# A change to a kernel

A Trainium2 kernel in raw Bass. Each change is traced through the code before it is run; then its result is given, and at the end why.

## The inputs

From the reference program:

~~~python
kernel_name = 'mk_seq_preln_d1_jaxref_r8_167e5a'
~~~

The reference program's inputs, by name, type and shape:

~~~text
L0_attn_x: float32 [2, 1024, 128]
L0_attn_Wq: float32 [128, 128]
L0_attn_bq: float32 [128]
L0_attn_Wk: float32 [128, 128]
L0_attn_bk: float32 [128]
L0_attn_Wv: float32 [128, 128]
L0_attn_bv: float32 [128]
L0_attn_Wo: float32 [128, 128]
L0_attn_bo: float32 [128]
L0_attn_rel_emb: float32 [32, 16]
L0_ffn_router_w: float32 [8, 128]
L0_ffn_router_b: float32 [8]
L0_ffn_w1: float32 [8, 128, 512]
L0_ffn_b1: float32 [8, 512]
L0_ffn_w2: float32 [8, 512, 128]
L0_ffn_b2: float32 [8, 128]
L0_ffn_gamma: float32 [128]
L0_ffn_beta: float32 [128]
~~~

## The kernel

This version passes the check below. Parts that the changes do not touch are left out, as marked.

~~~python
from contextlib import ExitStack
import numpy as np
import concourse.bass as bass
from concourse import mybir
F32 = mybir.dt.float32
BF16 = mybir.dt.bfloat16
FP16 = mybir.dt.float16
ALU = mybir.AluOpType
ACT = mybir.ActivationFunctionType
AX = mybir.AxisListType
B, N, D, H, HD = 2, 1024, 128, 16, 8
F = 512
NBUCKET, MAXDIST = 32, 128
SCALE = float(HD) ** -0.5
EPS = 1e-5
TILES = B * N // 128
TPB = N // 128
HG = 4
GPB = H // HG
G = B * GPB
NPART = 3
HP = HG // 2
KS = (NPART * 2 + 1) * HD
MROW = KS
KST = MROW + 2
IC = 512
NEG = -1.0e30
BSC = 64.0
LSC = 2048.0
MASK16 = -60000.0
BW = 384
NEARU = 240
XC = BW // 128
STEPS = [(ic, jb) for ic in range(N // IC) for jb in range(4 * (ic + 1))]
NSTEP = len(STEPS)
FIRST_STEP = {ic: STEPS.index((ic, 0)) for ic in range(N // IC)}
def step_cols(ic, jb):
    off = max(0, jb * 128 - ic * IC)
    return off, IC - off
# ... lines 40 to 58 left out
NU = len(UNITS)
NSM = 3
JOBS = list(range(NU))
SPLIT = {SPLIT0: 0, NU - 2: 1}
assert NU % NSM == 0
NEAR0, NEAR1 = 176, 240
def near_cols(ic, jb):
    i0 = ic * IC + step_cols(ic, jb)[0]
    out = []
    for c, n in enumerate((NEAR0, NEAR1)):
        end = min(jb * 128 + n, (ic + 1) * IC)
        if end > i0:
            out.append((c, i0 - jb * 128 + 64 - 64 * c, end - i0))
    return out
def order_of(g):
    ks = list(range(NU - 1))
    if g == 0:
        ks.remove(M0)
        ks.insert(M0_FIRST, M0)
    return ks
def stream():
    out = []
    for g in range(G):
        for k in order_of(g):
            if g and k == M1_BEFORE:
                out.append((g - 1, NU - 1))
            out.append((g, k))
    return out + [(G - 1, NU - 1)]
# ... lines 87 to 89 left out
STREAM = stream()
POS = {gk: n for n, gk in enumerate(STREAM)}
def side(k):
    return UNITS[k][2][0] % 2
def alone(jobs):
    return [(own, [k]) for own, k in jobs]
UNITS_AT = {
# ... lines 97 to 104 left out
RECIP_AFTER = (6, 14, 22, 30)
# ... lines 106 to 126 left out
WITHIN = [("y", 0), ("t", 0), ("h0", 0), ("y", 1), ("h1", 0), ("t", 1), ("h2", 0), ("h3", 0),
          ("h0", 1), ("h1", 1)]
WITHIN_AT = {1: 0, 4: 1, 5: 2, 6: 4, 8: 5, 9: 6, 10: 8, 11: 9}
AFTER = [("y", 2), ("o", 0), ("h2", 1), ("h3", 1), ("t", 2), ("o", 1), ("h0", 2), ("h1", 2), ("h2", 2),
         ("y", 3), ("h3", 2), ("o", 2), ("t", 3)] + [(f"h{f}", 3) for f in range(4)] + [("o", 3)]
TASKS2 = WITHIN + AFTER
BANKS2 = [4 + i % 2 for i in range(len(WITHIN))] + [i % 8 for i in range(len(AFTER))]
LAST_BANK = BANKS2[-1]
assert LAST_BANK == 1
def tasks_at(s):
    if s not in WITHIN_AT:
        return range(0)
    later = [v for k, v in WITHIN_AT.items() if k > s]
    return range(WITHIN_AT[s], min(later) if later else len(WITHIN))
def last_on_bank(n):
    return next((m for m in range(n - 1, -1, -1) if BANKS2[m] == BANKS2[n]), None)
def wait_apart(eng, semaphore, value):
    if not isinstance(value, int):
        value = eng.to_reg(value)
        eng.wait_ge(semaphore, 1)
    eng.wait_ge(semaphore, value)
def build(nc, x, early, late, vectors, table, out):
    ctx = ExitStack()
    with ctx:
        def sb(name, shape, dt=F32):
            return ctx.enter_context(nc.sbuf_tensor(name, shape, dt))
        def sem(name):
            return ctx.enter_context(nc.semaphore(name))
        X = sb("X", [128, TILES, D])
        XN = sb("XN", [128, TILES, D])
        xnT = sb("xnT", [128, B, N])
        QS = sb("QS", [128, B, 2, NPART, N], BF16)
        QA = sb("QA", [128, 2, 2, HP, IC], BF16)
        KA = sb("KA", [128, 2, 2, HP, IC], BF16)
        TT = sb("TT", [128, GPB, HG, NEARU], FP16)
        NBH = sb("NBH", [128, H, 256], BF16)
        VG = sb("VG", [128, TPB, G, HG, 2 * HD])
        PT = sb("PT", [128, 3, HG, IC])
        OT = sb("OT", [128, G, N])
        FM = sb("FM", [128, TPB, HG, 3])
        NM = sb("NM", [128, 2, 16])
        MC = sb("MC", [128, 2, 4, 2, 2, HP], BF16)
        mrow = sb("mrow", [8, 2, IC], BF16)
        junk = sb("junk", [128, NSM, HG, 256], BF16)
        eps = sb("eps", [128, 1])
# ... lines 172 to 174 left out
        warm = sb("warm", [128, 1])
        tmp4 = sb("tmp4", [128, TILES])
# ... lines 177 to 191 left out
        st6 = sb("st6", [128, TILES, 6])
        mv = sb("mv", [128, TILES, 2])
        sd = sb("sd", [128, TILES])
        rs = sb("rs", [128, TILES])
        U = sb("U", [128, 2, IC])
        Z = sb("Z", [128, 2, IC])
# ... lines 198 to 200 left out
        T2 = [work[:, 8 * IC:9 * IC], work[:, 9 * IC:10 * IC]] + [
            OT[:, 0:1, c * IC:(c + 1) * IC].rearrange("p o n -> p (o n)") for c in range(2)]
# ... lines 203 to 205 left out
        def hidden(c, f):
            if c % 2 == 0:
                return hid[0][:, f * IC:(f + 1) * IC]
            return hid[1 + f // 2][:, (f % 2) * IC:(f % 2 + 1) * IC]
        R = [PT[:, 1, :, :], OT[:, 4:6, :].rearrange("p g (c n) -> p (g c) n", n=IC)]
        TL = OT[:, 6:8, :].rearrange("p g n -> p (g n)").bitcast(FP16)[:, 0:NEARU * H]
        rev = PT[:, 0, :, :].rearrange("p h n -> p (h n)").bitcast(BF16)
        NUM, DEN = XN, xnT
        ps = ctx.enter_context(nc.psum_tensor("ps", [128, 8, 512], F32))
        ST = ps[:, 0:4, :].rearrange("p (b h) n -> p b h n", b=2)
        SM = ps[:, 4:4 + NSM, :]
        OV = ps[:, 7, :]
        qk_d = nc.dram_tensor("qk_scratch", (2, 2, 2 * G, NPART * HD, HP * IC), BF16, kind="Internal")
        f16_d = nc.dram_tensor("f16_scratch", (2, BW, H), FP16, kind="Internal")
        fr_d = nc.dram_tensor("fr_scratch", (BW, H), BF16, kind="Internal")
# ... lines 221 to 261 left out
        s_warm = sem("s_warm")
# ... lines 263 to 270 left out
        s_ov = sem("s_ov")
        s_g = [sem(f"s_g{i}") for i in range(4)]
        s_rc = sem("s_rc")
        s_d2 = sem("s_d2")
        e_at = sem("e_at")
        e_pe = {k: sem("e_pe_" + k) for k in ("y", "t", "h", "o")}
        e_x1 = sem("e_x1")
        e_v2 = sem("e_v2"); e_r2 = sem("e_r2")
        e_t = sem("e_t")
        e_tTs = sem("e_tTs")
        e_hs = sem("e_hs")
        e_tb = sem("e_tb"); e_xb = sem("e_xb")
        e_z = sem("e_z")
        e_v3 = sem("e_v3"); e_r3 = sem("e_r3")
        e_sc = sem("e_sc")
        e_u = sem("e_u")
        s_p2 = sem("s_p2")
        e_out = [sem(f"e_out{i}") for i in range(2)]
        block = ctx.enter_context(nc.Block())
        LOADED_Q, LOADED_K = 16 * 6, 16 * 4
        STORED_Q, STORED_K = 16 * HP, 16 * NPART
        LINE = HP * IC
        TILE = NPART * HD * LINE
        SIDE = 2 * G * TILE
        def load_q(eng, g, p, c):
            at = 2 * c * SIDE + 2 * g * TILE
            for e in range(2):
                for u in range(2):
                    r0 = 64 * e + 24 * u
                    eng.dma_start(QA[r0:r0 + 24, p, c, :, :].rearrange("r h n -> r (h n)"),
                                  bass.AP(qk_d, at + e * TILE, [[LINE, NPART * HD], [1, LINE]])
                                  ).then_inc(s_ldqk[p][c], 16)
            for e in range(2):
                eng.dma_start(QA[64 * e + 48:64 * e + KS, p, c, :, :].rearrange("r h n -> r (h n)"),
                              bass.AP(qk_d, at + e * TILE, [[NPART * LINE, HD], [1, LINE]])
                              ).then_inc(s_ldqk[p][c], 16)
        def load_k(eng, g, p, c, done=s_ldqk):
            at = (2 * c + 1) * SIDE + 2 * g * TILE
            for e in range(2):
                eng.dma_start(KA[64 * e:64 * e + 48, p, c, :, :].rearrange("r h n -> r (h n)"),
                              bass.AP(qk_d, at + e * TILE, [[LINE, 2 * HD], [0, NPART], [1, LINE]])
                              ).then_inc(done[p][c], 16)
            for e in range(2):
                eng.dma_start(KA[64 * e + 48:64 * e + KS, p, c, :, :].rearrange("r h n -> r (h n)"),
                              bass.AP(qk_d, at + e * TILE + 2 * HD * LINE, [[LINE, HD], [1, LINE]])
                              ).then_inc(done[p][c], 16)
        def store_rows(eng, b, c, hp, g0, g1, done):
            at = 2 * c * SIDE + b * 2 * GPB * TILE + 2 * g0 * TILE + hp * IC
            eng.dma_start(bass.AP(qk_d, at, [[NPART * LINE, 16 * (g1 - g0)], [LINE, NPART], [1, IC]]),
                          QS[64 * hp + 16 * g0:64 * hp + 16 * g1, b, 0, :, c * IC:(c + 1) * IC]).then_inc(done, 16)
        def store_keys(eng, b, c, a, g0, g1, done):
            at = (2 * c + 1) * SIDE + b * 2 * GPB * TILE + 2 * g0 * TILE + a * HD * LINE
            eng.dma_start(bass.AP(qk_d, at, [[TILE, 2 * (g1 - g0)], [IC, HD * HP], [1, IC]]),
                          QS[32 * g0:32 * g1, b, 1, a, c * IC:(c + 1) * IC]).then_inc(done, 16)
        def move_row(eng, e, p, half, done):
            r0 = 64 * e + MROW
            eng.dma_start(QA[r0:r0 + 2, p, half, :, :], mrow[4 * e:4 * e + 4, half, :]).then_inc(done, 16)
        @block.sync
        def _(sp):
            xv = x.rearrange("b (t p) d -> p (b t) d", p=128)
            for k in range(2 * B):
                sp.dma_start(X[:, 4 * k:4 * k + 4, :], xv[:, 4 * k:4 * k + 4, :]).then_inc(s_x[k], 16)
            sp.dma_start(rows[:, :, :], bass.AP(vectors.tensor, 0, [[0, 128], [D, 5], [1, D]])).then_inc(s_rows, 16)
            def store(b, c, qk, g0=0):
                if (b, c, qk) != (0, 0, 0):
                    sp.wait_ge(s_q3[b][qk], c + 1 if b or qk else c)
                for i in range(HP if qk == 0 else NPART):
                    (store_rows if qk == 0 else store_keys)(sp, b, c, i, g0, GPB, s_qst[b][c][qk])
            def move_m(p, half, g):
                sp.wait_ge(s_smf, POS[g, NU - 1 if half else M0] + NSM + 1)
                for e in range(2 if g else 1):
                    move_row(sp, e, p, half, s_md[half])
            def gather(g, c0, c1, done):
                b, hg = g // GPB, g % GPB
                num = NUM[:, b * TPB:(b + 1) * TPB, :].rearrange("p t d -> p (t d)")
                for h in range(HG):
                    r0 = 32 * hg + HD * h
                    sp.dma_start(DEN[r0:r0 + HD, b, c0:c1], OT[32 * h + HD:32 * h + 2 * HD, g, c0:c1]).then_inc(done, 16)
                for h in range(HG):
                    r0 = 32 * hg + HD * h
                    sp.dma_start(num[r0:r0 + HD, c0:c1], OT[32 * h:32 * h + HD, g, c0:c1]).then_inc(done, 16)
            sp.wait_ge(s_f, 1)
            sp.dma_start(bass.AP(fr_d, 0, [[H, 128], [128 * H, XC], [1, H]]), Fr[:, :, :]).then_inc(s_fst[0], 16)
            sp.wait_ge(s_fst[0], 16)
# ... lines 355 to 389 left out
            def gather_all(g):
                sp.wait_ge(s_ov, 2 + 2 * (g + 1))
                gather(g, 0, N, s_g[g // GPB])
            def load(g, p, sums=()):
# ... lines 394 to 406 left out
            def second_half(g, p):
                sp.wait_ge(s_str, 2 * NSTEP * (g - 1))
                load_q(sp, g, p, 1)
# ... lines 410 to 418 left out
            gather_all(5)
            move_m(1, 1, G - 1)
            gather_all(6)
            for c in range(2):
                sp.wait_ge(s_ov, 2 + 2 * (G - 1) + c + 1)
                gather(G - 1, c * IC, (c + 1) * IC, s_g[2 + c])
            ov = out.rearrange("b (t p) d -> p (b t) d", p=128)
            for c in range(4):
                sp.wait_ge(e_u, c + 1)
                sp.dma_start(ov[:, 4 * c:4 * c + 4, :],
                             U[:, c % 2, :].rearrange("p (t d) -> p t d", t=4)).then_inc(e_out[c % 2], 16)
            sp.wait_ge(e_out[0], 32)
            sp.wait_ge(e_out[1], 32)
        @block.gpsimd
        def _(pool):
            def ones(p):
                nc.gpsimd.memset(KA[:, p, :, :, :].rearrange("p c h n -> p (c h n)"), 1.0).then_inc(s_zero, 1)
            def add_bv(b):
                for half in range(2):
                    pool.wait_ge(s_vc, 2 * b + half + 1)
                    v = VG[:, 4 * half:4 * half + 4, b * GPB:(b + 1) * GPB, :, 0:HD].rearrange("p t g h d -> p t (g h) d")
                    bv = rows[:, 0, :].rearrange("p (o x d) -> p o x d", o=1, d=HD)
                    nc.gpsimd.tensor_tensor(v, v, bv.broadcast_to([128, 4, H, HD]), ALU.add).then_inc(s_v, 1)
            def second_batch_norm(k):
                for t in range(4 * k, 4 * k + 4):
                    last = nc.gpsimd.tensor_scalar(XN[:, t, :], X[:, t, :], mv[:, t, 0:1], rs[:, t:t + 1],
                                                   ALU.subtract, ALU.mult)
                last.then_inc(s_xn, 1)
# ... lines 447 to 450 left out
            pool.wait_ge(s_zero, 2)
            nc.gpsimd.memset(VG[:, :, :, :, HD:2 * HD].rearrange("p t g h d -> p (t g h) d"), 1.0).then_inc(s_zero, 1)
            pool.wait_ge(s_mid, 1)
            q = QS[:, 0, 0, :, 0:IC]
# ... lines 455 to 503 left out
            def own(ins):
                np2[0] += 1
                ins.then_inc(s_p2, 1)
                pool.wait_ge(s_p2, np2[0])
            def rstd(c, dst, ready, done, n):
                pool.wait_ge(ready, n)
                v = tmp4[:, 4 * c:4 * c + 4]
                own(nc.gpsimd.tensor_scalar(v, mv[:, 4 * c:4 * c + 4, 1], EPS, None, ALU.add))
                nc.gpsimd.tensor_tensor(dst[:, 4 * c:4 * c + 4], v, mhalf[:, 0:4], ALU.pow).then_inc(done, 1)
            def add_rows(c):
                pool.wait_ge(e_pe["t"], c + 1)
                t = T2[c].rearrange("p (t d) -> p t d", d=D)
                nc.gpsimd.tensor_tensor(t, t, rows[:, 4:5, :].broadcast_to([128, 4, D]), ALU.add).then_inc(e_tb, 1)
                x1 = X1[:, 4 * c:4 * c + 4, :]
                nc.gpsimd.tensor_tensor(x1, x1, rows[:, 3:4, :].broadcast_to([128, 4, D]), ALU.add).then_inc(e_xb, 1)
# ... lines 519 to 523 left out
            rstd(2, sd, e_v2, e_r2, 3)
            rstd(0, rs, e_v3, e_r3, 1)
            add_rows(2)
            rstd(1, rs, e_v3, e_r3, 2)
            rstd(3, sd, e_v2, e_r2, 4)
            add_rows(3)
            rstd(2, rs, e_v3, e_r3, 3)
            rstd(3, rs, e_v3, e_r3, 4)
        @block.scalar
        def _(act):
            act.dma_start(table_s[:, :], table).then_inc(s_tab, 16)
            act.dma_start(early_s[:, :], early).then_inc(s_early, 16)
            act.wait_ge(s_eps, 1)
            nc.scalar.activation(warm[:, :], eps[:, :], ACT.Sqrt).then_inc(s_warm, 1)
            def turned(b, half):
                act.wait_ge(s_tp, TASK["T", b, half] + 1)
                nc.scalar.copy(xnT[:, b, half * IC:(half + 1) * IC], ps[:, BANK["T", b, half], :]).then_inc(s_xt, 1)
            def first_parts(c):
                for qk in range(2):
                    act.wait_ge(s_tp, TASK["QK"[qk], 0, c] + 1)
                    nc.scalar.activation(QS[:, 0, qk, 0, c * IC:(c + 1) * IC], ps[:, BANK["QK"[qk], 0, c], :],
                                         ACT.Identity, bias=cols[:, qk:qk + 1]).then_inc(s_q1, 1)
            def whole(c):
                for qk in range(2):
                    act.wait_ge(s_tp, TASK["QK"[qk], 1, c] + 1)
                    nc.scalar.activation(R[1][:, 2 * c + qk, :], ps[:, BANK["QK"[qk], 1, c], :],
                                         ACT.Identity, bias=cols[:, qk:qk + 1]).then_inc(s_r, 1)
            def copy_v(b, half):
                act.wait_ge(s_tp, TASK["V", b, half] + 1)
                nc.scalar.copy(VG[:, 4 * half:4 * half + 4, b * GPB:(b + 1) * GPB, :, 0:HD].rearrange("p t g h d -> p t (g h) d"),
                               ps[:, BANK["V", b, half], :].rearrange("p (t x d) -> p t x d", t=4, d=HD)
                               ).then_inc(s_vc, 1)
            def copy_nbh(i):
                act.wait_ge(s_flip, i + 1)
                nc.scalar.copy(NBH[:, :, 32 * i:32 * i + 32],
                               ps[:, FLIP_BANK[i], :].rearrange("p (c h) -> p h c", h=H)).then_inc(s_nbh, 1)
            def deviation(k, n=1):
                act.wait_ge(s_var, k + n)
                nc.scalar.activation(sd[:, 4 * k:4 * (k + n)], mv[:, 4 * k:4 * (k + n), 1], ACT.Sqrt,
                                     bias=eps[:, :]).then_inc(s_sd, 1)
            def copy_tt(hg):
                nc.scalar.copy(TT[:, hg, :, :], TL.rearrange("p (u h) -> p h u", h=H)[:, HG * hg:HG * hg + HG, :]).then_inc(s_tt, 1)
# ... lines 566 to 595 left out
            def exps(g, s):
                off, w = step_cols(*STEPS[s])
                for q in range(2):
                    act.wait_ge(s_str, 2 * NSTEP * g + 2 * s + q + 1)
                    if q == 0:
                        act.wait_ge(s_pv, NSTEP * g + s + 1)
                    nc.scalar.activation(PT[:, s % 3, 2 * q:2 * q + 2, off:off + w],
                                         ST[:, q, :, off:off + w], ACT.Exp).then_inc(s_exp, 1)
            def sums(g, ic):
                act.wait_ge(s_pv, NSTEP * g + 3 + (NSTEP if ic else FIRST_STEP[1]))
                nc.scalar.copy(OT[:, bass.ds(g, 1), ic * IC:(ic + 1) * IC].rearrange("p o n -> p (o n)"),
                               OV[:, :]).then_inc(s_ov, 1)
            def group(g, last=False, first=False):
                for s in range(NSTEP):
                    if first and s == FIRST_STEP[1] - 1:
                        for hg in range(1, GPB):
                            copy_tt(hg)
                        act.wait_ge(s_smf, POS[0, NU - 1] + NSM + 1)
                        move_row(act, 1, 0, 1, s_mda[1])
                    if s + 1 < NSTEP:
                        exps(g, s + 1)
                    elif not last:
                        exps(g + 1, 0)
                    if s == FIRST_STEP[1] - 1:
                        sums(g, 0)
                    if last:
                        for n in tasks_at(s):
                            task(n)
                sums(g, 1)
            def task(n):
                kind, c = TASKS2[n]
                bank = ps[:, BANKS2[n], :]
                if kind == "t":
                    act.wait_ge(e_pe["t"], c + 1)
                    nc.scalar.copy(tT[:, c % 2, :], bank).then_inc(e_tTs, 1)
                elif kind[0] == "h":
                    f = int(kind[1])
                    act.wait_ge(e_pe["h"], h_count(n))
                    nc.scalar.activation(hidden(c, f), bank, ACT.Relu,
                                         bias=cols[:, 4 + f:5 + f]).then_inc(e_hs, 1)
            exps(0, 0)
            for r in range(0, G // 2 - 1):
                for p in range(2):
                    group(2 * r + p, first=r + p == 0)
            group(G - 2)
            group(G - 1, last=True)
            for n in range(len(WITHIN), len(TASKS2)):
                task(n)
        @block.vector
        def _(dve):
            n0 = [0]
            def own(ins):
                n0[0] += 1
                ins.then_inc(s_d0, 1)
                dve.wait_ge(s_d0, n0[0])
            nc.vector.memset(eps[:, :], EPS).then_inc(s_eps, 1)
            nc.vector.memset(idle[:, :], 0.0).then_inc(s_idle, 1)
            nc.vector.memset(OV[:, :], 0.0).then_inc(s_ov, 2)
            nc.vector.memset(FM[:, :, :, :], NEG).then_inc(s_smf, NSM)
            nc.vector.memset(st6[:, :, :], 0.0).then_inc(s_exp, 2)
            dve.wait_ge(s_exp, 2)
            def stats0(k):
                dve.wait_ge(s_x[k], 16)
                for t in range(4 * k, 4 * k + 4):
                    last = nc.vector.bn_stats(st6[:, t, :], X[:, t, :])
                own(last)
                for t in range(4 * k, 4 * k + 4):
                    last = nc.vector.bn_aggr(mv[:, t, :], st6[:, t, :])
                last.then_inc(s_var, 1)
            def norm(k):
                dve.wait_ge(s_sd, k + 1)
                own(nc.vector.reciprocal(rs[:, 4 * k:4 * k + 4], sd[:, 4 * k:4 * k + 4]))
                for t in range(4 * k, 4 * k + 4):
                    last = nc.vector.tensor_scalar(XN[:, t, :], X[:, t, :], mv[:, t, 0:1], rs[:, t:t + 1],
                                                   ALU.subtract, ALU.mult)
                last.then_inc(s_xn, 1)
            def split(c, qk):
                k = c * 2 + qk
                dve.wait_ge(s_q1, k + 1)
                bank = ps[:, BANK["QK"[qk], 0, c], :]
                q = QS[:, 0, qk, :, c * IC:(c + 1) * IC]
                R_ = bank if c else R[0][:, k, :]
                own(nc.vector.scalar_tensor_tensor(R_, bank, cols[:, qk:qk + 1], q[:, 0, :],
                                                   ALU.add, ALU.subtract))
                nc.vector.tensor_copy(q[:, 1, :], R_).then_inc(s_mid, 1)
                if k:
                    dve.wait_ge(s_mid, k + 1)
                    nc.vector.tensor_tensor(q[:, 2, :], R_, q[:, 1, :], ALU.subtract).then_inc(s_q3[0][qk], 1)
            mask = [mk_s[:, a, :, :].broadcast_to([128, XC, H]) for a in range(2)]
            def bias_rows():
                dve.wait_ge(s_tp, TASK["F", 0, 1] + 1)
                nc.vector.scalar_tensor_tensor(Fr[:, :, :], table_of(1), SCALE, mask[1], ALU.mult, ALU.add).then_inc(s_f, 1)
            def bias_columns():
                dve.wait_ge(s_tp, TASK["F", 0, 0] + 1)
                nc.vector.scalar_tensor_tensor(Ff[:, :, :], table_of(0), SCALE / BSC, mask[0],
                                               ALU.mult, ALU.add).then_inc(s_ff, 1)
            def table_of(a):
                return ps[:, BANK["F", 0, a], 0:XC * H].rearrange("p (c h) -> p c h", c=XC)
            def copy_nbh(i):
                dve.wait_ge(s_flip, i + 1)
                nc.vector.tensor_copy(NBH[:, :, 32 * i:32 * i + 32],
                                      ps[:, FLIP_BANK[i], :].rearrange("p (c h) -> p h c", h=H)).then_inc(s_nbd, 1)
# ... lines 698 to 751 left out
            def invert_first(i):
                if i == 0:
                    dve.wait_ge(s_g[0], 128 * GPB)
                den = DEN[:, 0, 128 * i:128 * i + 128]
                nc.vector.reciprocal(den, den).then_inc(s_rc, 1)
            dve.wait_ge(s_nbh, len(NBH_ACT))
            dve.wait_ge(s_nbd, len(NBH_DVE))
            for g, k in STREAM:
                unit(g, g % 2, k)
                if g == G - 1 and k in RECIP_AFTER:
                    invert_first(RECIP_AFTER.index(k))
            n2 = [0]
            def own2(ins):
                n2[0] += 1
                ins.then_inc(s_d2, 1)
                dve.wait_ge(s_d2, n2[0])
            def invert(c, part, parts):
                w = IC // parts
                if c >= 2:
                    dve.wait_ge(s_g[1], 128 * (GPB - 1))
                    dve.wait_ge(s_g[c], 128)
                den = DEN[:, c // 2, (c % 2) * IC + part * w:(c % 2) * IC + (part + 1) * w]
                own2(nc.vector.reciprocal(den, den))
            def normalise(c):
                if c == 0:
                    dve.wait_ge(s_rc, len(RECIP_AFTER))
                num = NUM[:, 4 * c:4 * c + 4, :].rearrange("p t d -> p (t d)")
                nc.vector.tensor_tensor(num, num, DEN[:, c // 2, (c % 2) * IC:(c % 2 + 1) * IC],
                                        ALU.mult).then_inc(e_at, 1)
            def stats(src, c, done):
                for i in range(4):
                    last = nc.vector.bn_stats(st6[:, 4 * c + i, :], src(i))
                own2(last)
                for t in range(4 * c, 4 * c + 4):
                    last = nc.vector.bn_aggr(mv[:, t, :], st6[:, t, :])
                last.then_inc(done, 1)
            def residual(c):
                dve.wait_ge(e_pe["y"], c + 1)
                nc.vector.tensor_tensor(X1[:, 4 * c:4 * c + 4, :].rearrange("p t d -> p (t d)"),
                                        ps[:, BANKS2[TASKS2.index(("y", c))], :],
                                        X[:, 4 * c:4 * c + 4, :].rearrange("p t d -> p (t d)"), ALU.add).then_inc(e_x1, 1)
                dve.wait_ge(e_x1, c + 1)
                stats(lambda i: X1[:, 4 * c + i, :], c, e_v2)
            def norm2(c):
                dve.wait_ge(e_r2, c + 1)
                for i in range(4):
                    t = 4 * c + i
                    last = nc.vector.tensor_scalar(T2[c][:, i * 128:(i + 1) * 128], X1[:, t, :], mv[:, t, 0:1],
                                                   sd[:, t:t + 1], ALU.subtract, ALU.mult)
                last.then_inc(e_t, 1)
            def ffn_sum(c):
                got = (ps[:, LAST_BANK:LAST_BANK + 4, 0:128] if c == 3 else
                       ps[:, BANKS2[TASKS2.index(("o", c))], :].rearrange("p (t d) -> p t d", d=D))
                dve.wait_ge(e_pe["o"], c + 1)
                dve.wait_ge(e_tb, c + 1)
                nc.vector.tensor_tensor(Z[:, c % 2, :].rearrange("p (t d) -> p t d", d=D), got,
                                        T2[c].rearrange("p (t d) -> p t d", d=D),
                                        ALU.add).then_inc(e_z, 1)
                dve.wait_ge(e_z, c + 1)
                stats(lambda i: Z[:, c % 2, i * 128:(i + 1) * 128], c, e_v3)
            def scaled(c):
                dve.wait_ge(e_v3, c + 1)
                if c >= 2:
                    dve.wait_ge(e_out[c % 2], 16)
                for i in range(4):
                    z, u = (a[:, c % 2, i * 128:(i + 1) * 128] for a in (Z, U))
                    last = nc.vector.scalar_tensor_tensor(u, z, mv[:, 4 * c + i, 0:1], rows[:, 2, :],
                                                          ALU.subtract, ALU.mult)
                last.then_inc(e_sc, 1)
            def finish(c):
                dve.wait_ge(e_sc, c + 1)
                dve.wait_ge(e_r3, c + 1)
                dve.wait_ge(e_xb, c + 1)
                for i in range(4):
                    t, u = 4 * c + i, U[:, c % 2, i * 128:(i + 1) * 128]
                    last = nc.vector.scalar_tensor_tensor(u, u, rs[:, t:t + 1], X1[:, t, :], ALU.mult, ALU.add)
                last.then_inc(e_u, 1)
            dve.wait_ge(s_xb, TILES)
            normalise(0)
# ... lines 831 to 838 left out
            normalise(2)
            residual(2)
            norm2(2)
            ffn_sum(0)
            scaled(0)
            invert(3, 0, 1)
            normalise(3)
            ffn_sum(1)
            residual(3)
            norm2(3)
            finish(0)
            scaled(1)
            finish(1)
            ffn_sum(2)
            scaled(2)
            finish(2)
            ffn_sum(3)
            scaled(3)
            finish(3)
        @block.tensor
        def _(pe):
            def task_f(a):
                for c in range(XC):
                    last = nc.tensor.matmul(ps[:, BANK["F", 0, a], c * H:(c + 1) * H],
                                            oh_s[:, a, c * 128:(c + 1) * 128], emb_s[:, :],
                                            start=True, stop=True)
                last.then_inc(s_tp, 1)
            def task_t(b, half):
                pe.wait_ge(s_xn, 2 * b + half + 1)
                for i in range(4):
                    last = nc.tensor.transpose(ps[:, BANK["T", b, half], i * 128:(i + 1) * 128],
                                               XN[:, b * TPB + 4 * half + i, :], idf[:, :])
                last.then_inc(s_tp, 1)
            def task_qk(b, c, qk):
                pe.wait_ge(s_xt, 2 * b + c + 1)
                nc.tensor.matmul(ps[:, BANK["QK"[qk], b, c], :], (wq_s, wk_s)[qk][:, :],
                                 xnT[:, b, c * IC:(c + 1) * IC], start=True, stop=True).then_inc(s_tp, 1)
            def task_v(b, half):
                for i in range(4):
                    j0 = (4 * half + i) * 128
                    last = nc.tensor.matmul(ps[:, BANK["V", b, half], i * 128:(i + 1) * 128],
                                            xnT[:, b, j0:j0 + 128], wv_s[:, :], start=True, stop=True)
                last.then_inc(s_tp, 1)
            def task_flip(i):
                if i >= 4:
                    by_act = i - 4 in NBH_ACT
                    pe.wait_ge(s_nbh if by_act else s_nbd, (NBH_ACT if by_act else NBH_DVE).index(i - 4) + 1)
                nc.tensor.matmul(ps[:, FLIP_BANK[i], :], flb[:, 64:192], rev[:, 512 * i:512 * i + 512],
                                 start=True, stop=True).then_inc(s_flip, 1)
            def keep_busy(bank, count):
                for _ in range(count):
                    nc.tensor.matmul(ps[:, bank, :], idle[:, 0:128], idle[:, :], start=True, stop=True)
            def second_batch(kind, half):
                if kind == "T":
                    task_t(1, half)
                elif kind == "V":
                    pe.wait_ge(s_r, half + 1)
                    task_v(1, half)
                else:
                    qk = "QK".index(kind)
                    if half == 0:
                        pe.wait_ge(s_vc, qk + 1)
                    task_qk(1, half, qk)
# ... lines 902 to 928 left out
            def operands(p, half, n):
                pe.wait_ge(s_ldqk[p][half], LOADED_Q * n)
                pe.wait_ge(s_ldk[p][half], LOADED_K * n)
            def row_maxima(g, k):
                u, n = UNITS[k], POS[g, k]
                bank, half = SM[:, n % NSM, :], u[1]
                pe.wait_ge(s_smf, n + 1)
                pe.wait_ge(s_ms, 2 * g + half + 1)
                for i in range(4):
                    last = nc.tensor.transpose(bank.bitcast(BF16)[0:8, i * 128:(i + 1) * 128],
                                               MC[:, half, i, :, :, :].rearrange("p e q h -> p (e q h)"), idb[:, :])
                last.then_inc(s_smr, 1)
            def pieces_of(k):
                u = UNITS[k]
                ib = u[1]
                if u[0] == "far":
                    j0, w = u[3], u[4]
                else:
                    j0, w = max(0, ib - 1) * 128, 128 if ib == 0 else 256
                cuts = [(j0, w)] if j0 // IC == (j0 + w - 1) // IC else [(j0, IC - j0), (IC, j0 + w - IC)]
                return [(i * w + j - j0, ib, h // 2, j, nj) for i, h in enumerate(u[2]) for j, nj in cuts]
# ... lines 950 to 1001 left out
            def values(g, p, s):
                ic, jb = STEPS[s]
                off, w = step_cols(ic, jb)
                if jb == 0:
                    pe.wait_ge(s_ov, 2 * g + ic + 2)
                pe.wait_ge(s_exp, 2 * NSTEP * g + 2 * s + 4)
                for h in range(HG):
                    last = nc.tensor.matmul(OV[32 * h:32 * h + 2 * HD, off:off + w], VG[:, jb, g, h, :],
                                            PT[:, s % 3, h, off:off + w], start=(jb == 0),
                                            stop=(jb == 4 * ic + 3), skip_group_check=True)
                last.then_inc(s_pv, 1)
            def task(n):
                kind, c = TASKS2[n]
                bank = ps[:, BANKS2[n], :]
                if n == 0:
                    pe.wait_ge(s_late, 16)
                    pe.wait_ge(s_smf, NSM + NU * G)
                if BANKS2[n] >= 6 and n < len(WITHIN) + 8:
                    pe.wait_ge(s_ov, 2 + 2 * G)
                m = last_on_bank(n)
                if m is not None:
                    k, cm = TASKS2[m]
                    if k[0] == "h":
                        pe.wait_ge(e_hs, h_count(m))
                    else:
                        pe.wait_ge({"y": e_x1, "t": e_tTs, "o": e_z}[k], cm + 1)
                if kind == "y":
                    pe.wait_ge(e_at, c + 1)
                    for i in range(4):
                        last = nc.tensor.matmul(bank[:, i * 128:(i + 1) * 128], NUM[:, 4 * c + i, :], wo_s[:, :],
                                                start=True, stop=True)
                elif kind == "t":
                    pe.wait_ge(e_t, c + 1)
                    for i in range(4):
                        last = nc.tensor.transpose(bank[:, i * 128:(i + 1) * 128], T2[c][:, i * 128:(i + 1) * 128], idf[:, :])
                elif kind[0] == "h":
                    f = int(kind[1])
                    pe.wait_ge(e_tTs, c + 1)
                    last = nc.tensor.matmul(bank, w1_s[:, f * 128:(f + 1) * 128], tT[:, c % 2, :], start=True, stop=True)
                else:
                    def tile_of(i):
                        return ps[:, LAST_BANK + i, 0:128] if c == 3 else bank[:, i * 128:(i + 1) * 128]
                    if c == 3:
                        for ready, count in ((e_x1, 4), (e_z, 3), (e_tTs, 4)):
                            pe.wait_ge(ready, count)
                    order = ([(f, i) for f in range(4) for i in range(4)] if c == 3 else
                             [(f, i) for i in range(4) for f in range(4)])
                    for k, (f, i) in enumerate(order):
                        if k < 4 or (c == 3 and i == 0):
                            pe.wait_ge(e_hs, h_count(TASKS2.index((f"h{f}", c))))
                        last = nc.tensor.matmul(tile_of(i), hidden(c, f)[:, i * 128:(i + 1) * 128],
                                                w2_s[:, f, :], start=(f == 0), stop=(f == 3), skip_group_check=True)
                last.then_inc(e_pe[kind[0]], 1)
            def group(g, p, load, last=False, first=False):
                def s_units_at(s, gap):
                    if first:
                        pos = POS0.get(gap)
                        jobs = alone(SLOTS0.get((s, pos), []))
                    else:
                        pos, jobs = None, UNITS_AT.get((s, gap), [])
                    for later, ks in jobs:
                        if later and last:
                            continue
                        for k in ks:
                            if later and k in HALF_UNITS:
                                operands(1 - p, HALF_UNITS[k], load)
                        if first and (later, ks) == (0, [NU - 1]):
                            pe.wait_ge(s_exp, 2 * FIRST_STEP[1] + 1)
                            keep_busy(0, 3)
                        job(g + later, 1 - p if later else p, *ks)
                    if first and (s, pos) == (FIRST_STEP[1] - 2, 2):
                        keep_busy(0, 4)
                for s in range(NSTEP):
                    if s + 1 < NSTEP:
                        at = (g, p, s + 1)
                    else:
                        at = None if last else (g + 1, 1 - p, 0)
                        if g + 1 < GPB:
                            pe.wait_ge(s_tt, g + 2)
                    s_units_at(s, 0)
                    if at:
                        scores(*at, 0)
                    s_units_at(s, 1)
                    if at:
                        scores(*at, 1)
                    s_units_at(s, 2)
                    if at:
                        biases(at[0] % GPB, at[2], 0)
                    s_units_at(s, 3)
                    if at:
                        biases(at[0] % GPB, at[2], 1)
                    s_units_at(s, 4)
                    if s == 0 and g % GPB == 0:
                        pe.wait_ge(s_v, 2 + 2 * (g // GPB))
                        pe.wait_ge(s_zero, 3)
                    values(g, p, s)
                    s_units_at(s, 6)
                    if last:
                        for n in tasks_at(s):
                            task(n)
            HALF_UNITS = {0: 0, min(k for k, u in enumerate(UNITS) if u[0] != "m" and u[1] >= 4): 1}
# ... lines 1103 to 1135 left out
def h_count(n):
    return sum(k[0] == "h" for k, _ in TASKS2[:n + 1])
def stage0_tasks():
    order = [("F", 0, 1), ("T", 0, 0), ("Q", 0, 0), ("K", 0, 0), ("F", 0, 0),
             ("T", 0, 1), ("Q", 0, 1), ("K", 0, 1), ("V", 0, 0), ("V", 0, 1)]
    for half in range(2):
        order += [(kind, 1, half) for kind in "TQKV"]
    bank = {("F", 0, 1): 6, ("F", 0, 0): 5}
    bank.update({("T", 0, 0): 0, ("T", 0, 1): 3, ("Q", 0, 0): 2, ("K", 0, 0): 3, ("Q", 0, 1): 4,
                 ("K", 0, 1): 5, ("V", 0, 0): 2, ("V", 0, 1): 3,
                 ("T", 1, 0): 0, ("T", 1, 1): 1, ("Q", 1, 0): 2, ("K", 1, 0): 3, ("Q", 1, 1): 0,
                 ("K", 1, 1): 1, ("V", 1, 0): 2, ("V", 1, 1): 3})
    return {t: n for n, t in enumerate(order)}, bank
TASK, BANK = stage0_tasks()
FLIP_BANK = [6, 7, 0, 1, 6, 7, 0, 1]
NBH_ACT, NBH_DVE = (0, 2, 4, 5, 6, 7), (1, 3)
def _bucket(n):
    n = np.asarray(n)
    exact = NBUCKET // 2
    large = exact + (np.log(np.maximum(n, 1).astype(np.float32) / np.float32(exact))
                     / np.float32(np.log(MAXDIST / exact)) * np.float32(NBUCKET - exact)).astype(np.int32)
    return np.where(n < exact, np.maximum(n, 0), np.minimum(large, NBUCKET - 1))
# ... lines 1158 to 1177 left out
def kernel(L0_attn_x, L0_attn_Wq, L0_attn_bq, L0_attn_Wk, L0_attn_bk, L0_attn_Wv, L0_attn_bv, L0_attn_Wo,
# ... lines 1179 to 1203 left out
    for k, a in arrays.items():
        ins[k] = nc.dram_tensor("in_" + k, a.shape, _mybir.dt.from_np(a.dtype), kind="ExternalInput").ap()
        feed["in_" + k] = a
    out = nc.dram_tensor("out_0", (B, N, D), F32, kind="ExternalOutput").ap()
# ... lines 1208 to 1211 left out
~~~

## The check

Each version is built for the chip and then run in the instruction-level simulator with its race detector on. The run must end, and the outputs must be finite and agree with the reference within bounds. A version can fail by a data race, a semaphore race, a deadlock, NaN or inf, wrong values, a read of memory that it has not written, or a refusal by the build. The simulator fills memory that was never written with NaN and refuses most reads of bytes that still belong to an earlier tile. The race detector takes semaphore waits and drains, with what follows from them, as order. Queue order serves between TensorE's matmuls and transposes, except in the row-tile case below; on another engine it does not order a compute instruction's write after an earlier compute instruction's read, whatever the distance. It also counts as data races, when nothing orders them, two engines on one PSUM bank and 32-partition quadrant, reads included; two matmuls from different row tiles of one tiling mode into one bank and quadrant; and two Pool instructions in which different Q7 cores both read or both write the same 16 partitions, the cores being counted from each operand's start partition. A wait on an engine's compute instruction covers its earlier compute instructions. Most reads of SBUF or PSUM bytes last written under another tensor's name are refused, padding included.

## Change 1, to the kernel above

~~~diff
--- before.py
+++ after.py
@@ -127,12 +127,19 @@
 WITHIN = [("y", 0), ("t", 0), ("h0", 0), ("y", 1), ("h1", 0), ("t", 1), ("h2", 0), ("h3", 0),
           ("h0", 1), ("h1", 1)]
 WITHIN_AT = {1: 0, 4: 1, 5: 2, 6: 4, 8: 5, 9: 6, 10: 8, 11: 9}
-AFTER = [("y", 2), ("o", 0), ("h2", 1), ("h3", 1), ("t", 2), ("o", 1), ("h0", 2), ("h1", 2), ("h2", 2),
-         ("y", 3), ("h3", 2), ("o", 2), ("t", 3)] + [(f"h{f}", 3) for f in range(4)] + [("o", 3)]
+AFTER = ([("y", 2), ("o", 0), ("h2", 1), ("h3", 1), ("t", 2), ("o", 1), ("y", 3)] + [(f"h{f}", 2) for f in range(4)]
+         + [("p", 2), ("t", 3), ("o", 2)] + [(f"h{f}", 3) for f in range(4)] + [("p", 3), ("o", 3)])
 TASKS2 = WITHIN + AFTER
-BANKS2 = [4 + i % 2 for i in range(len(WITHIN))] + [i % 8 for i in range(len(AFTER))]
-LAST_BANK = BANKS2[-1]
-assert LAST_BANK == 1
+def after_banks():
+    out, n = [], 0
+    for kind, c in AFTER:
+        if (kind, c) == ("o", 2):
+            out.append(out[AFTER.index(("p", c))])
+        else:
+            out.append(n % 8)
+            n += 1
+    return out
+BANKS2 = [4 + i % 2 for i in range(len(WITHIN))] + after_banks()
 def tasks_at(s):
     if s not in WITHIN_AT:
         return range(0)
@@ -273,7 +280,9 @@
         s_rc = sem("s_rc")
         s_d2 = sem("s_d2")
         e_at = sem("e_at")
-        e_pe = {k: sem("e_pe_" + k) for k in ("y", "t", "h", "o")}
+        e_pe = {k: sem("e_pe_" + k) for k in ("y", "t", "h", "p", "o")}
+        e_q3 = sem("e_q3")
+        s_gn = sem("s_gn")
         e_x1 = sem("e_x1")
         e_v2 = sem("e_v2"); e_r2 = sem("e_r2")
         e_t = sem("e_t")
@@ -325,6 +334,17 @@
         def move_row(eng, e, p, half, done):
             r0 = 64 * e + MROW
             eng.dma_start(QA[r0:r0 + 2, p, half, :, :], mrow[4 * e:4 * e + 4, half, :]).then_inc(done, 16)
+        def gather_den(eng, g, c0, c1, done):
+            b, hg = g // GPB, g % GPB
+            for h in range(HG):
+                r0 = 32 * hg + HD * h
+                eng.dma_start(DEN[r0:r0 + HD, b, c0:c1], OT[32 * h + HD:32 * h + 2 * HD, g, c0:c1]).then_inc(done, 16)
+        def gather_num(eng, g, c0, c1, done):
+            b, hg = g // GPB, g % GPB
+            num = NUM[:, b * TPB:(b + 1) * TPB, :].rearrange("p t d -> p (t d)")
+            for h in range(HG):
+                r0 = 32 * hg + HD * h
+                eng.dma_start(num[r0:r0 + HD, c0:c1], OT[32 * h:32 * h + HD, g, c0:c1]).then_inc(done, 16)
         @block.sync
         def _(sp):
             xv = x.rearrange("b (t p) d -> p (b t) d", p=128)
@@ -341,14 +361,8 @@
                 for e in range(2 if g else 1):
                     move_row(sp, e, p, half, s_md[half])
             def gather(g, c0, c1, done):
-                b, hg = g // GPB, g % GPB
-                num = NUM[:, b * TPB:(b + 1) * TPB, :].rearrange("p t d -> p (t d)")
-                for h in range(HG):
-                    r0 = 32 * hg + HD * h
-                    sp.dma_start(DEN[r0:r0 + HD, b, c0:c1], OT[32 * h + HD:32 * h + 2 * HD, g, c0:c1]).then_inc(done, 16)
-                for h in range(HG):
-                    r0 = 32 * hg + HD * h
-                    sp.dma_start(num[r0:r0 + HD, c0:c1], OT[32 * h:32 * h + HD, g, c0:c1]).then_inc(done, 16)
+                gather_den(sp, g, c0, c1, done)
+                gather_num(sp, g, c0, c1, done)
             sp.wait_ge(s_f, 1)
             sp.dma_start(bass.AP(fr_d, 0, [[H, 128], [128 * H, XC], [1, H]]), Fr[:, :, :]).then_inc(s_fst[0], 16)
             sp.wait_ge(s_fst[0], 16)
@@ -419,16 +433,21 @@
             gather_all(5)
             move_m(1, 1, G - 1)
             gather_all(6)
-            for c in range(2):
-                sp.wait_ge(s_ov, 2 + 2 * (G - 1) + c + 1)
-                gather(G - 1, c * IC, (c + 1) * IC, s_g[2 + c])
+            sp.wait_ge(s_ov, 2 + 2 * (G - 1) + 1)
+            gather(G - 1, 0, IC, s_g[2])
+            sp.wait_ge(s_ov, 2 + 2 * G)
+            gather_den(sp, G - 1, IC, N, s_g[3])
             ov = out.rearrange("b (t p) d -> p (b t) d", p=128)
-            for c in range(4):
+            for c in range(3):
                 sp.wait_ge(e_u, c + 1)
                 sp.dma_start(ov[:, 4 * c:4 * c + 4, :],
                              U[:, c % 2, :].rearrange("p (t d) -> p t d", t=4)).then_inc(e_out[c % 2], 16)
+            for half in range(2):
+                sp.wait_ge(e_u, 4 + half)
+                sp.dma_start(ov[:, 12 + 2 * half:14 + 2 * half, :],
+                             U[:, 1, 256 * half:256 * half + 256].rearrange("p (t d) -> p t d", t=2)).then_inc(e_out[1], 16)
             sp.wait_ge(e_out[0], 32)
-            sp.wait_ge(e_out[1], 32)
+            sp.wait_ge(e_out[1], 48)
         @block.gpsimd
         def _(pool):
             def ones(p):
@@ -524,11 +543,10 @@
             rstd(2, sd, e_v2, e_r2, 3)
             rstd(0, rs, e_v3, e_r3, 1)
             add_rows(2)
+            rstd(3, sd, e_v2, e_r2, 4)
             rstd(1, rs, e_v3, e_r3, 2)
-            rstd(3, sd, e_v2, e_r2, 4)
             add_rows(3)
             rstd(2, rs, e_v3, e_r3, 3)
-            rstd(3, rs, e_v3, e_r3, 4)
         @block.scalar
         def _(act):
             act.dma_start(table_s[:, :], table).then_inc(s_tab, 16)
@@ -639,8 +657,16 @@
                     group(2 * r + p, first=r + p == 0)
             group(G - 2)
             group(G - 1, last=True)
+            act.wait_ge(s_ov, 2 + 2 * G)
+            gather_num(act, G - 1, IC, N, s_gn)
             for n in range(len(WITHIN), len(TASKS2)):
                 task(n)
+            act.wait_ge(s_warm, 2)
+            nc.scalar.activation(warm[:, :], eps[:, :], ACT.Sqrt).then_inc(s_warm, 1)
+            for half in range(2):
+                t0 = 12 + 2 * half
+                act.wait_ge(e_v3, 4 + half)
+                nc.scalar.activation(tmp4[:, t0:t0 + 2], mv[:, t0:t0 + 2, 1], ACT.Sqrt, bias=eps[:, :]).then_inc(e_q3, 1)
         @block.vector
         def _(dve):
             n0 = [0]
@@ -769,21 +795,23 @@
                 w = IC // parts
                 if c >= 2:
                     dve.wait_ge(s_g[1], 128 * (GPB - 1))
-                    dve.wait_ge(s_g[c], 128)
+                    dve.wait_ge(s_g[c], 128 if c == 2 else 64)
                 den = DEN[:, c // 2, (c % 2) * IC + part * w:(c % 2) * IC + (part + 1) * w]
                 own2(nc.vector.reciprocal(den, den))
             def normalise(c):
                 if c == 0:
                     dve.wait_ge(s_rc, len(RECIP_AFTER))
+                if c == 3:
+                    dve.wait_ge(s_gn, 64)
                 num = NUM[:, 4 * c:4 * c + 4, :].rearrange("p t d -> p (t d)")
                 nc.vector.tensor_tensor(num, num, DEN[:, c // 2, (c % 2) * IC:(c % 2 + 1) * IC],
                                         ALU.mult).then_inc(e_at, 1)
-            def stats(src, c, done):
-                for i in range(4):
+            def stats(src, c, done, tiles=range(4)):
+                for i in tiles:
                     last = nc.vector.bn_stats(st6[:, 4 * c + i, :], src(i))
                 own2(last)
-                for t in range(4 * c, 4 * c + 4):
-                    last = nc.vector.bn_aggr(mv[:, t, :], st6[:, t, :])
+                for i in tiles:
+                    last = nc.vector.bn_aggr(mv[:, 4 * c + i, :], st6[:, 4 * c + i, :])
                 last.then_inc(done, 1)
             def residual(c):
                 dve.wait_ge(e_pe["y"], c + 1)
@@ -799,30 +827,40 @@
                     last = nc.vector.tensor_scalar(T2[c][:, i * 128:(i + 1) * 128], X1[:, t, :], mv[:, t, 0:1],
                                                    sd[:, t:t + 1], ALU.subtract, ALU.mult)
                 last.then_inc(e_t, 1)
-            def ffn_sum(c):
-                got = (ps[:, LAST_BANK:LAST_BANK + 4, 0:128] if c == 3 else
-                       ps[:, BANKS2[TASKS2.index(("o", c))], :].rearrange("p (t d) -> p t d", d=D))
-                dve.wait_ge(e_pe["o"], c + 1)
+            def tiles_of(c, half):
+                return range(4) if c < 3 else range(2 * half, 2 * half + 2)
+            def ffn_sum(c, half=0):
+                if c == 3 and half == 0:
+                    dve.wait_ge(e_pe["p"], 2)
+                else:
+                    dve.wait_ge(e_pe["o"], c + 1)
+                tiles = tiles_of(c, half)
+                bank = BANKS2[TASKS2.index(("p" if (c, half) == (3, 0) else "o", c))]
+                i0, i1 = tiles[0] * 128, tiles[-1] * 128 + 128
                 dve.wait_ge(e_tb, c + 1)
-                nc.vector.tensor_tensor(Z[:, c % 2, :].rearrange("p (t d) -> p t d", d=D), got,
-                                        T2[c].rearrange("p (t d) -> p t d", d=D),
+                nc.vector.tensor_tensor(Z[:, c % 2, i0:i1], ps[:, bank, i0:i1], T2[c][:, i0:i1],
                                         ALU.add).then_inc(e_z, 1)
-                dve.wait_ge(e_z, c + 1)
-                stats(lambda i: Z[:, c % 2, i * 128:(i + 1) * 128], c, e_v3)
-            def scaled(c):
-                dve.wait_ge(e_v3, c + 1)
-                if c >= 2:
+                dve.wait_ge(e_z, c + half + 1)
+                stats(lambda i: Z[:, c % 2, i * 128:(i + 1) * 128], c, e_v3, tiles)
+            def scaled(c, half=0):
+                dve.wait_ge(e_v3, c + half + 1)
+                if c >= 2 and half == 0:
                     dve.wait_ge(e_out[c % 2], 16)
-                for i in range(4):
+                for i in tiles_of(c, half):
                     z, u = (a[:, c % 2, i * 128:(i + 1) * 128] for a in (Z, U))
                     last = nc.vector.scalar_tensor_tensor(u, z, mv[:, 4 * c + i, 0:1], rows[:, 2, :],
                                                           ALU.subtract, ALU.mult)
                 last.then_inc(e_sc, 1)
-            def finish(c):
-                dve.wait_ge(e_sc, c + 1)
-                dve.wait_ge(e_r3, c + 1)
+            def finish(c, half=0):
+                if c == 3:
+                    t0 = 12 + 2 * half
+                    dve.wait_ge(e_q3, half + 1)
+                    own2(nc.vector.reciprocal(rs[:, t0:t0 + 2], tmp4[:, t0:t0 + 2]))
+                else:
+                    dve.wait_ge(e_r3, c + 1)
+                dve.wait_ge(e_sc, c + half + 1)
                 dve.wait_ge(e_xb, c + 1)
-                for i in range(4):
+                for i in tiles_of(c, half):
                     t, u = 4 * c + i, U[:, c % 2, i * 128:(i + 1) * 128]
                     last = nc.vector.scalar_tensor_tensor(u, u, rs[:, t:t + 1], X1[:, t, :], ALU.mult, ALU.add)
                 last.then_inc(e_u, 1)
@@ -839,22 +877,23 @@
             normalise(2)
             residual(2)
             norm2(2)
-            ffn_sum(0)
-            scaled(0)
             invert(3, 0, 1)
             normalise(3)
+            ffn_sum(0)
+            residual(3)
+            scaled(0)
+            norm2(3)
             ffn_sum(1)
-            residual(3)
-            norm2(3)
             finish(0)
             scaled(1)
             finish(1)
             ffn_sum(2)
             scaled(2)
             finish(2)
-            ffn_sum(3)
-            scaled(3)
-            finish(3)
+            for half in range(2):
+                ffn_sum(3, half)
+                scaled(3, half)
+                finish(3, half)
         @block.tensor
         def _(pe):
             def task_f(a):
@@ -1019,12 +1058,12 @@
                 if BANKS2[n] >= 6 and n < len(WITHIN) + 8:
                     pe.wait_ge(s_ov, 2 + 2 * G)
                 m = last_on_bank(n)
-                if m is not None:
+                if m is not None and (kind, c) != ("o", 2):
                     k, cm = TASKS2[m]
                     if k[0] == "h":
                         pe.wait_ge(e_hs, h_count(m))
                     else:
-                        pe.wait_ge({"y": e_x1, "t": e_tTs, "o": e_z}[k], cm + 1)
+                        pe.wait_ge({"y": e_x1, "t": e_tTs, "o": e_z, "p": e_z}[k], cm + 1)
                 if kind == "y":
                     pe.wait_ge(e_at, c + 1)
                     for i in range(4):
@@ -1039,17 +1078,11 @@
                     pe.wait_ge(e_tTs, c + 1)
                     last = nc.tensor.matmul(bank, w1_s[:, f * 128:(f + 1) * 128], tT[:, c % 2, :], start=True, stop=True)
                 else:
-                    def tile_of(i):
-                        return ps[:, LAST_BANK + i, 0:128] if c == 3 else bank[:, i * 128:(i + 1) * 128]
-                    if c == 3:
-                        for ready, count in ((e_x1, 4), (e_z, 3), (e_tTs, 4)):
-                            pe.wait_ge(ready, count)
-                    order = ([(f, i) for f in range(4) for i in range(4)] if c == 3 else
-                             [(f, i) for i in range(4) for f in range(4)])
-                    for k, (f, i) in enumerate(order):
-                        if k < 4 or (c == 3 and i == 0):
+                    tiles = range(4) if c < 2 else range(2) if kind == "p" else range(2, 4)
+                    for k, (i, f) in enumerate((i, f) for i in tiles for f in range(4)):
+                        if k < 4:
                             pe.wait_ge(e_hs, h_count(TASKS2.index((f"h{f}", c))))
-                        last = nc.tensor.matmul(tile_of(i), hidden(c, f)[:, i * 128:(i + 1) * 128],
+                        last = nc.tensor.matmul(bank[:, i * 128:(i + 1) * 128], hidden(c, f)[:, i * 128:(i + 1) * 128],
                                                 w2_s[:, f, :], start=(f == 0), stop=(f == 3), skip_group_check=True)
                 last.then_inc(e_pe[kind[0]], 1)
             def group(g, p, load, last=False, first=False):
~~~

### Trace

1. The hunks in order.
- `AFTER` is reordered, with new kinds `("p", 2)` and `("p", 3)`. `after_banks()` gives `("o", 2)` the bank of `("p", 2)`. `LAST_BANK` goes.
- New semaphores: `e_pe["p"]`, `e_q3`, `s_gn`.
- `gather` is split into `gather_den` and `gather_num`. For the last group's second half, numerators move to the Activation queue on `s_gn`, and denominators stay on SP on `s_g[3]`.
- Output chunk 3 goes out in two halves. The final `e_out[1]` wait is 48.
- Pool: `rstd(3, sd)` moves ahead of `rstd(1, rs)`, and `rstd(3, rs)` goes.
- ScalarE: the gather, a wait on `s_warm` 2, a warming Sqrt, and two Sqrts into `tmp4[:, 12:16]`.
- VectorE: `stats`, `ffn_sum`, `scaled` and `finish` take halves, and the tail order changes.
- TensorE: `task` handles "p", and the tile and bank logic changes.

2. Banks by hand. `AFTER` is y2 0, o0 1, h2,1 2, h3,1 3, t2 4, o1 5, y3 6, h0,2 7, h1,2 0, h2,2 1, h3,2 2, p2 3, t3 4, o2 3 (copied from `out[11]`), h0,3 5, h1,3 6, h2,3 7, h3,3 0, p3 1, o3 2. `out[11]` exists when o2 is reached at index 13.

3. Is each bank free when TensorE rewrites it?
- y3 is n = 16 and h0,2 is n = 17. Both are below 18, so `pe.wait_ge(s_ov, 2 + 2 * G)` covers banks 6 and 7. The task-0 wait on `s_smf` frees SM bank 6.
- h1,2 waits `e_x1` 3 (y2), h2,2 waits `e_z` 1 (o0), and h3,2 and p2 wait `e_hs`. t3 waits `e_tTs` 3.
- h0,3 waits `e_z` 2 (o1), h1,3 waits `e_x1` 4 (y3). h2,3, h3,3, p3 and o3 wait `e_hs` for h0,2, h1,2, h2,2 and h3,2.
- o2 skips its wait. Only TensorE has touched bank 3 since p2, because `ffn_sum(2)` waits `e_pe["o"]` 3.
No bank is rewritten under a reader.

4. Do p2 and o2 in one bank spoil each other's sums? p2 runs tiles 0 and 1, each with f = 0..3 in sequence, and o2 does the same for tiles 2 and 3. By the Trainium skill's PSUM page, `first_mm` clears written-bits and not data, and each tile's group ends before the next starts. The data of tiles 0 and 1 survives. For chunk 3, p3 and o3 have banks 1 and 2, so `ffn_sum(3, 0)` on bank 1 can run beside o3 on bank 2.

5. Counts. `e_pe["p"]` is 1 after p2 and 2 after p3, and half 0 waits 2. `e_pe["o"]` reaches 4 at o3. `e_z`, `e_v3`, `e_sc` and `e_u` run 1, 2, 3 for chunks 0 to 2, then 4 and 5; the waits use `c + half + 1`, which is 4 and 5. SP waits `e_u` 4 and 5. `e_out[1]` gets 16 from chunk 1 plus 16 plus 16, which is 48, the full total. `scaled(3, 0)` waits 16 before either half store can be issued, so no other increment can meet that wait.

6. Gather: group 7 gives b = 1, hg = 3, rows 96 to 127, columns 512 to 1023. Four numerator DMAs add 64 to `s_gn`, and four denominator DMAs add 64 to `s_g[3]`; `invert(3)` and `normalise(3)` wait exactly those. `invert(3)` also waits `s_g[1]` 384, covering groups 4 to 6 in NUM. ScalarE's `act.wait_ge(s_ov, 2 + 2 * G)` is 18, reached by its own last copy, so OT has landed. Could XN still be read by early transposes? `sums` waits `s_pv` from TensorE, and that covers the earlier transposes there. Closed.

7. Could the new order deadlock?
- VectorE: `normalise(3)` needs `s_ov` 18, reached by the end of ScalarE's groups, which depend only on WITHIN tasks. `ffn_sum(0)` needs o0, and `residual(3)` needs y3, preceded on TensorE by o1, which needs h3,1 on ScalarE and bank 5's relu only.
- `norm2(3)` needs `e_r2` 4. Pool passes `rstd(0, rs)` (`e_v3` 1, from `ffn_sum(0)`) and `add_rows(2)` (t2, fed by `norm2(2)`) first, then `rstd(3, sd)` on `e_v2` 4 from `residual(3)`. All producers stand earlier on VectorE.
- `finish(1)` needs `rstd(1, rs)` on `e_v3` 2, from `ffn_sum(1)`. `ffn_sum(2)` needs o2, behind t3, which needs `e_t` 4 from `norm2(3)`. `finish(2)` needs `add_rows(3)`, which needs t3. No cycle here.
- Tail: ScalarE waits `e_v3` 4, VectorE then waits `e_q3` 1, and the second half follows with 5 and 2.

8. `act.wait_ge(s_warm, 2)`: the printed increments are one, after the first Sqrt. Is there a second? Top-level ScalarE lines 566 to 595 are left out, and they sit where the table would turn from Sqrt to Exp. A first increment with no printed wait suggests a second warming there, but the printed lines do not settle it, and no guess supports a hang.

9. Reuse of `tmp4[:, 12:16]`: Pool's `rstd(3, sd)` wrote and read it. VectorE waited `e_r2` 4 in `norm2(3)` before raising `e_v3` to 4, so ScalarE's write follows Pool's read. `mv[12:16]` rewritten by `bn_aggr`: its readers are Pool, ordered by `e_r2`, and `norm2(3)`, whose `e_t` 4 leads through t3 to `e_pe["p"]` 2. `st6` follows `e_v2` and `e_r2` likewise. `rs[:, 12:16]` was last read in stage 0, and TensorE's transposes waited on that. The new reciprocals are fenced by `own2`.

10. Z and U: `ffn_sum(2)` writes Z[0] after `finish(0)` waited `e_sc` 1, and `ffn_sum(3, ·)` writes Z[1] after `finish(1)` waited `e_sc` 2. The half-1 writes to U[1] use columns 256 to 511 while the first half store reads 0 to 255. Hidden buffers: h0,2 overwrites chunk 0's after `e_pe["h"]`, which covers o0; chunk 3's follow o1 the same way. tT slot 1 is rewritten after t3, later than chunk 1's h matmuls.

11. Operands: the VectorE add has one PSUM input. The Sqrt has fp32 SBUF operands and a [128, 1] bias as used before. The stores view 256 columns as t = 2. All are legal. Values: reciprocal of sqrt(var + eps) replaces the power −1/2, well within tolerance.

12. Weighing: no printed line yields a race, a lost count or a wrong sum. The riskiest new access is ScalarE's numerator gather feeding `normalise(3)`, closed by `dve.wait_ge(s_gn, 64)`. The residual doubt is the unseen second increment of `s_warm`, whose absence would hang ScalarE. The forecast is a pass.

Verdict before the run: it passes the check (chance of passing: 83 in 100).

### Result

The version passed the check. It also gave the right result on a Trainium2 chip.

## Why change 1 passed

A near version failed with a data race:

~~~text
PsumBankConflict: PSUM bank conflict (core 0): DVE READ(ps) and the earlier PE WRITE(ps) both use PSUM bank 1, partitions 0-31, and nothing orders them: the earlier instruction is PE instruction #2739 and engine DVE is only synchronized with PE instructions through #2731.
Prior Instruction I-5876 :  PE Matmult out=[dt.float32@ps_set+896:[[4096, 128], [1, 128]]] in=[dt.float32@late_s_set+1024:[[1152, 128], [1, 128]], dt.float32@KA_set+896:[[2048, 128], [1, 128]]] start_tensor_calc=False stop_tensor_calc=True tile_size=(128, 128) tile_position=(0, 0)  update:S[e_pe_o]++1
[cut]
~~~

From that version to this one:

~~~diff
--- before.py
+++ after.py
@@ -134,5 +134,5 @@
     out, n = [], 0
     for kind, c in AFTER:
-        if kind == "o" and c >= 2:
+        if (kind, c) == ("o", 2):
             out.append(out[AFTER.index(("p", c))])
         else:
@@ -836,7 +836,8 @@
                     dve.wait_ge(e_pe["o"], c + 1)
                 tiles = tiles_of(c, half)
+                bank = BANKS2[TASKS2.index(("p" if (c, half) == (3, 0) else "o", c))]
                 i0, i1 = tiles[0] * 128, tiles[-1] * 128 + 128
                 dve.wait_ge(e_tb, c + 1)
-                nc.vector.tensor_tensor(Z[:, c % 2, i0:i1], ps[:, BANKS2[TASKS2.index(("o", c))], i0:i1], T2[c][:, i0:i1],
+                nc.vector.tensor_tensor(Z[:, c % 2, i0:i1], ps[:, bank, i0:i1], T2[c][:, i0:i1],
                                         ALU.add).then_inc(e_z, 1)
                 dve.wait_ge(e_z, c + half + 1)
@@ -1058,10 +1059,10 @@
                     pe.wait_ge(s_ov, 2 + 2 * G)
                 m = last_on_bank(n)
-                if m is not None and (kind != "o" or c < 2):
+                if m is not None and (kind, c) != ("o", 2):
                     k, cm = TASKS2[m]
                     if k[0] == "h":
                         pe.wait_ge(e_hs, h_count(m))
                     else:
-                        pe.wait_ge({"y": e_x1, "t": e_tTs, "o": e_z}[k], cm + 1)
+                        pe.wait_ge({"y": e_x1, "t": e_tTs, "o": e_z, "p": e_z}[k], cm + 1)
                 if kind == "y":
                     pe.wait_ge(e_at, c + 1)
~~~

The easiest break is at the last chunk, where VectorE starts on tiles 0 and 1 while TensorE still writes tiles 2 and 3. `dve.wait_ge(e_pe["p"], 2)` covers p3 only; nothing in `ffn_sum(3, 0)` waits for o3. That is safe only if the two use different banks. `if (kind, c) == ("o", 2):` shares a bank for chunk 2 alone, so p3 has bank 1 and o3 bank 2, and `bank = BANKS2[TASKS2.index(("p" if (c, half) == (3, 0) else "o", c))]` reads the matching one. Chunk 2 may share bank 3, because its single read waits `e_pe["o"]` 3.

In the near version, `if kind == "o" and c >= 2:` put o3 into p3's bank. Its message names a DVE read and a PE write of bank 1, partitions 0-31, with `update:S[e_pe_o]++1` at column 896 (bank 1, column 384: tile 3), while DVE was synchronized only through #2731, eight instructions earlier: o3's eight matmuls. The rule, from the message and the PSUM skill page, is that two engines on one bank and quadrant collide even at disjoint columns. With its own bank, o3 also gets back its wait through `(kind, c) != ("o", 2)`; bank 2's last user is h3,2, so that is `e_hs`, at a count that the `e_hs` waits of p2 and p3 already cover.

The trace in hindsight. The forecast was right. Step 4 decided it: "`ffn_sum(3, 0)` on bank 1 can run beside o3 on bank 2" is exactly what the near version lacked, and step 3 closes o3's `e_hs` wait. The bank list in step 2 recounts correctly: y3 n = 16, h0,2 n = 17, p3 bank 1, o3 bank 2. The counts in steps 5 and 6 hold: `e_out[1]` 48, `s_gn` 64, `s_g[1]` 384.

Step 3's words "`ffn_sum(2)` waits `e_pe["o"]` 3" are the reason chunk 2 may share bank 3.

Step 8 left the second `s_warm` increment open because it lies in left-out lines; the run ended, so the wait is met. The final verdict leaned on that unseen increment.

To carry over. When a reader's wait is narrowed to part of a PSUM result, check that the later matmuls write another bank, since disjoint columns of one bank still collide; then check that the new bank's previous reader is waited for.
